# A change to a kernel

A Trainium2 kernel in Tile for eight cores. Each change is traced through the code before it is run; then its result is given, and at the end why.

## The inputs

From the reference program:

~~~python
kernel_name = 'mk_adaln_d1_jaxref_r8_d82fc0'
~~~

The reference program's inputs, by name, type and shape, before any split over the cores:

~~~text
L0_attn_x: bfloat16 [8, 1024, 128]
L0_attn_W1: bfloat16 [128, 128]
L0_attn_b1: bfloat16 [128]
L0_attn_W2: bfloat16 [128, 16]
L0_attn_b2: bfloat16 [16]
L0_attn_W3: bfloat16 [128, 16]
L0_attn_b3: bfloat16 [16]
L0_attn_Wl1: bfloat16 [128, 128]
L0_attn_bl1: bfloat16 [128]
L0_attn_Wl2: bfloat16 [128, 128]
L0_attn_bl2: bfloat16 [128]
L0_attn_Wf1: bfloat16 [256, 128]
L0_attn_bf1: bfloat16 [128]
L0_attn_Wf2: bfloat16 [128, 128]
L0_attn_bf2: bfloat16 [128]
L0_attn_state_init: bfloat16 [1, 128, 16]
L0_attn_A: bfloat16 [128, 16]
L0_ffn_W1: bfloat16 [8, 128, 512]
L0_ffn_b1: bfloat16 [8, 512]
L0_ffn_W2: bfloat16 [8, 512, 128]
L0_ffn_b2: bfloat16 [8, 128]
L0_ffn_Wr: bfloat16 [128, 8]
L0_ffn_br: bfloat16 [8]
L0_c: bfloat16 [8, 128]
L0_wmod: bfloat16 [128, 768]
~~~

## The kernel

This version passes the check below. Lines that stand in the diff are not repeated here, as marked.

~~~python
from concourse import bass, mybir
BF = mybir.dt.bfloat16
F16 = mybir.dt.float16
F32 = mybir.dt.float32
I32 = mybir.dt.int32
ACT = mybir.ActivationFunctionType
ALU = mybir.AluOpType
AX = mybir.AxisListType
ET = mybir.EngineType
NJ = 4
T = NJ * 128
# ... lines 12 to 17 stand in the diff
def run(gen):
    while True:
        try:
            next(gen)
        except StopIteration as e:
            return e.value
def weave(main, fill, ratio, skip=0):
    res = [None, None]
    alive = [True, True]
    def step(k, g):
        if alive[k]:
            try:
                next(g)
            except StopIteration as e:
                res[k], alive[k] = e.value, False
    n, acc = 0, 0.0
    while alive[0]:
        step(0, main)
        n += 1
        if n > skip:
            acc += ratio
            while acc >= 1:
                step(1, fill)
                acc -= 1
    while alive[1]:
        step(1, fill)
    return res
def kernel(tc, ins, outs):
    nc = tc.nc
    out = outs[0]
    V, S, G, PE = nc.vector, nc.scalar, nc.gpsimd, nc.tensor
    P = lambda k: ins["L0_attn_" + k]
    F = lambda k: ins["L0_ffn_" + k]
    from contextlib import ExitStack
    with ExitStack() as st:
        cp = st.enter_context(tc.sbuf_pool(name="const", bufs=1))
        wp = st.enter_context(tc.sbuf_pool(name="work", bufs=2))
# ... lines 55 to 91 stand in the diff
        b2p = cp.tile([128, 128], BF, name="b2p")
        warm = cp.tile([128, 512], F16, name="warm")
        V.memset(warm[:], 0.0)
        eps = cp.tile([128, 1], F32, name="eps")
        V.memset(eps[:], 1e-5)
        identb = cp.tile([128, 128], BF, name="identb")
        V.tensor_scalar(identb[:], io_f[:], 0.0, None, op0=ALU.is_equal)
        ident = cp.tile([128, 128], F16, name="ident")
# ... lines 100 to 106 stand in the diff
        io_j = cp.tile([128, 8], F32, name="io_j")
        G.iota(io_j[:], [[-16, 8]], base=0, channel_multiplier=1, allow_small_or_imprecise_dtypes=True)
        rev8 = cp.tile([128, 8], F32, name="rev8")
        G.iota(rev8[:], [[-1, 8]], base=8, channel_multiplier=0, allow_small_or_imprecise_dtypes=True)
        rev_p = cp.tile([128, 1], F32, name="rev_p")
        G.iota(rev_p[:], [[0, 1]], base=8, channel_multiplier=-1, allow_small_or_imprecise_dtypes=True)
        def ln_stats(src, tag):
            bs = wp.tile([128, NJ, 6], F32, name="bs" + tag, tag="bs")
            mv = wp.tile([128, NJ, 2], F32, name="mv" + tag, tag="mv")
            for j in range(NJ):
                V.bn_stats(bs[:, j, :], src[:, j, :])
            for j in range(NJ):
                V.bn_aggr(mv[:, j, :], bs[:, j, :])
            return mv
        def ln_rstd(mv, tag):
            lv = wp.tile([128, NJ], F32, name="lv" + tag, tag="lv")
            S.activation(lv[:], mv[:, :, 1], ACT.Ln, bias=eps[:])
            r = wp.tile([128, NJ], F32, name="r" + tag, tag="ln_r")
            S.activation(r[:], lv[:], ACT.Exp, scale=-0.5)
            return r
        def ln_apply(src, dst, mv, r, j):
# ... lines 128 to 179 stand in the diff
        H = cp.tile([128, 16, 8], F16, name="H")
        sgn = cp.tile([128, 16], F32, name="sgn")
        Zn = cp.tile([128, 128, 16], BF, name="Zn")
        Znf = Zn[:].rearrange("k j n -> k (j n)")
        W2rep = cp.tile([128, 128], BF, name="W2rep")
        W3rep = cp.tile([128, 128], BF, name="W3rep")
        na = cp.tile([128, 16], BF, name="na")
        def consts_z():
            a1 = cp.tile([128, 16], BF, name="a1")
            V.tensor_scalar(a1[:], A[:], -1.0, None, op0=ALU.mult)
            V.tensor_tensor(na[:], a1[:], A[:], op=ALU.min)
            for q in range(4):
                sl = slice(q * 32, q * 32 + 32)
                G.tensor_tensor(Zn[:, sl, :], identb[:, sl].unsqueeze(2).to_broadcast([128, 32, 16]),
                                na[:].unsqueeze(1).to_broadcast([128, 32, 16]), op=ALU.mult)
        def consts_w():
            G.tensor_copy(W3rep[:].rearrange("k (a n) -> k a n", a=8), W3a[:].unsqueeze(1).to_broadcast([128, 8, 16]))
            G.tensor_copy(W2rep[:].rearrange("k (a n) -> k a n", a=8), W2a[:].unsqueeze(1).to_broadcast([128, 8, 16]))
        def consts_g():
# ... lines 199 to 204 stand in the diff
            mj0 = cp.tile([128, 8], F32, name="mj0")
            V.tensor_scalar(mj0[:], io_j[:], 0.0, None, op0=ALU.is_ge)
            maskj = cp.tile([128, 8], F32, name="maskj")
            V.scalar_tensor_tensor(maskj[:], io_j[:], 15.0, mj0[:], op0=ALU.is_le, op1=ALU.mult)
            yield
            gsg = cp.tile([128, 256], F32, name="gsg")
            V.tensor_scalar(gsg[:], gps[:, 0:256], 0.0, 2.0, op0=ALU.is_ge, op1=ALU.mult)
            gab = cp.tile([128, 256], F32, name="gab")
            V.scalar_tensor_tensor(gab[:], gsg[:], -1.0, gps[:, 0:256], op0=ALU.add, op1=ALU.mult)
            V.tensor_scalar(gab[:], gab[:], 0.25, None, op0=ALU.max)
            V.scalar_tensor_tensor(gg[:], gsg[:], -1.0, gab[:], op0=ALU.add, op1=ALU.mult)
            yield
            V.tensor_tensor(diag_ga[:], ident[:], ga_bc, op=ALU.mult)
            Hm = cp.tile([128, 16, 8], F32, name="Hm")
            V.tensor_tensor(Hm[:], h0T[:].unsqueeze(2).to_broadcast([128, 16, 8]),
# ... lines 220 to 341 stand in the diff
            mv = ln_stats(x2, "b")
            yield
            r = ln_rstd(mv, "b")
            yield
# ... lines 346 to 357 stand in the diff
                          skip_group_check=True)
            yield
            lg = wp.tile([128, NJ, 8], F32, name="lg")
            V.tensor_tensor(lg[:], lp[:, 0:NJ * 8].rearrange("p (j e) -> p j e", j=NJ),
                            br[:].unsqueeze(1).to_broadcast([128, NJ, 8]), op=ALU.add)
            mx = wp.tile([128, NJ], F32, name="mx")
            V.tensor_reduce(mx[:], lg[:], axis=AX.X, op=ALU.max)
            V.tensor_tensor(lg[:], lg[:], mx[:].unsqueeze(2).to_broadcast([128, NJ, 8]), op=ALU.subtract)
            w8 = wp.tile([128, NJ, 8], F32, name="w8")
            V.scalar_tensor_tensor(w8[:], lg[:], 0.0, rev8[:].unsqueeze(1).to_broadcast([128, NJ, 8]),
# ... lines 368 to 390 stand in the diff
        def gate_of(lg):
            u = wp.tile([128, NJ, 8], F32, name="u")
            S.activation(u[:], lg[:], ACT.Tanh, scale=0.5)
            d = wp.tile([128, NJ, 8], F32, name="ud")
            V.tensor_scalar(d[:], u[:], -1.0, 1.0, op0=ALU.mult, op1=ALU.add)
            V.reciprocal(d[:], d[:])
            V.scalar_tensor_tensor(d[:], u[:], 1.0, d[:], op0=ALU.add, op1=ALU.mult)
            gate = wp.tile([128, NJ], F32, name="gate")
            V.tensor_reduce(gate[:], d[:], axis=AX.X, op=ALU.add)
            V.reciprocal(gate[:], gate[:])
# ... lines 401 to 410 stand in the diff
            zs = [pp.tile([128, T], F32, name="z", tag="z", bufs=3) for _ in range(2)]
            for h in range(2):
# ... lines 413 to 429 stand in the diff
                t = l2_tile(j, hid, oh, ohT, gate, x2, ob)
                next(t)
                if prev is not None:
                    run(prev)
                prev = t
                yield
            run(prev)
            yield
        def exchange(i, ob):
            every = cp.tile([128, 8, NJ * 128], BF, name=f"every{i}")
            with tc.collective(replica_groups=[list(range(8))], shared_outs=[every[:]], sems=1) as cc_:
                (recv,) = cc_.sems
                inc = cc_.remote_dma_broadcast_einops(every[:], ob[:].rearrange("p j d -> p (j d)"), remote_sem=recv,
                                                      repeat="R p f -> S p R f")
                cc_.wait_inc(recv, inc, acquire=[every[:]])
            for r in range(8):
                (nc.sync, nc.scalar)[r % 2].dma_start(
                    out=out[r, :, :].rearrange("(p j) d -> p j d", j=8)[:, i * NJ:(i + 1) * NJ, :],
                    in_=every[:, r, :].rearrange("p (j d) -> p j d", j=NJ))
        consts_z()
        consts_w()
        G.memset(b1p[:], 0.0)
        G.memset(b2p[:], 0.0)
        W1s = load("W1s", F("W1")[:, :, :].rearrange("e k f -> k e f"), [128, 8, 512], nc.sync)
# ... lines 454 to 503 stand in the diff
        obB = wp.tile([128, NJ, 128], BF, name="ob")
        run(l2(hidB, rtB[2], rtB[3], gateB, rtB[0], obB))
        exchange(1, obB)
~~~

## The check

Each version is built for the chip and then run in the instruction-level simulator with its race detector on. The run must end, and the outputs must be finite and agree with the reference within bounds. A version can fail by a data race, a semaphore race, a deadlock, NaN or inf, wrong values, a read of memory that it has not written, or a refusal by the build. The simulator fills memory that was never written with NaN and refuses most reads of bytes that still belong to an earlier tile. Tile gives a tile its slot at its first write; tiles of one tag take their slots in the order in which the code first writes them, while other ready work may be reordered; a deadlock over slots is found when the kernel is built.

## Change 1, to the kernel above

~~~diff
--- before.py
+++ after.py
@@ -12,6 +12,7 @@
 TH = T // 2
 POOL_PAIRS = (0, 2, 3, 5, 6)
 MASK_POOL = (5, 6, 7)
+MASK_ORDER = (5, 0, 6, 1, 2, 7, 3, 4)
 def input_shard_spec():
     m = ("core_a", "core_b", "hbm")
     return {"L0_attn_x": (m, None, None), "L0_c": (m, None)}
@@ -55,37 +56,38 @@
         pp = st.enter_context(tc.psum_pool(name="ps", bufs=1))
         st.enter_context(tc.manual_schedule(engines={ET.PE, ET.Activation, ET.DVE, ET.Pool, ET.SP}))
         def mm_tile(dt=F32, name="mm"):
-            return pp.tile([128, 512], dt, name=name, tag="mm", bufs=4)
+            return pp.tile([128, 512], dt, name=name, tag="mm", bufs=3)
         def load(name, ap, shape, eng, dt=BF):
             t = cp.tile(shape, dt, name="w_" + name)
             eng.dma_start(out=t[:], in_=ap)
             return t
+        colh = cp.tile([128, 6], BF, name="colh")
+        nc.scalar.dma_start(out=colh[:, 0:1], in_=ins["L0_c"][:, :].rearrange("o k -> k o"))
+        S.preload_act_table_set("natural_log_exp_and_others")
+        for i, k in enumerate(("bl1", "bl2", "bf1", "bf2", "b1")):
+            nc.scalar.dma_start(out=colh[:, 1 + i:2 + i], in_=P(k)[:].unsqueeze(1))
         xt_ = cp.tile([128, 8, 128], BF, name="x_in")
         xv = P("x")[0, :, :].rearrange("(p j) d -> p j d", j=8)
         nc.sync.dma_start(out=xt_[:, 0:4, :], in_=xv[:, 0:4, :])
-        rows = cp.tile([8, 128], BF, name="rows")
-        nc.scalar.dma_start(out=rows[0:1, :], in_=ins["L0_c"][:, :])
-        S.preload_act_table_set("natural_log_exp_and_others")
-        for i, k in enumerate(("bl1", "bl2", "bf1", "bf2", "b1")):
-            nc.sync.dma_start(out=rows[1 + i:2 + i, :], in_=P(k)[:].unsqueeze(0))
-        for i, k in ((6, "b2"), (7, "b3")):
+        wmod = load("wmod", ins["L0_wmod"][:, :], [128, 768], nc.sync)
+        Wl1 = load("Wl1", P("Wl1")[:, :], [128, 128], nc.sync)
+        W1a = load("W1a", P("W1")[:, :], [128, 128], nc.sync)
+        Wf2 = load("Wf2", P("Wf2")[:, :], [128, 128], nc.sync)
+        Wl2 = load("Wl2", P("Wl2")[:, :], [128, 128], nc.sync)
+        Wf1 = load("Wf1", P("Wf1")[:, :].rearrange("(a k) h -> k a h", a=2), [128, 2, 128], nc.sync)
+        nc.sync.dma_start(out=xt_[:, 4:8, :], in_=xv[:, 4:8, :])
+        io_f = cp.tile([128, 128], F32, name="io_f")
+        G.iota(io_f[:], [[1, 128]], base=0, channel_multiplier=-1, allow_small_or_imprecise_dtypes=True)
+        A = load("A", P("A")[:, :], [128, 16], nc.gpsimd)
+        Ar = load("Ar", P("A")[:, :].rearrange("(c e) n -> c (e n)", e=8), [16, 128], nc.gpsimd)
+        h0r = load("h0", P("state_init")[0, :, :].rearrange("(c e) n -> c (e n)", e=8), [16, 128], nc.gpsimd)
+        W3a = load("W3a", P("W3")[:, :], [128, 16], nc.gpsimd)
+        W2a = load("W2a", P("W2")[:, :], [128, 16], nc.gpsimd)
+        rows = cp.tile([2, 128], BF, name="rows")
+        for i, k in enumerate(("b2", "b3")):
             nc.sync.dma_start(
                 out=rows[i:i + 1, :].rearrange("o (a n) -> o a n", a=8),
                 in_=P(k)[:].unsqueeze(0).unsqueeze(0).to_broadcast([1, 8, 16]))
-        io_f = cp.tile([128, 128], F32, name="io_f")
-        G.iota(io_f[:], [[1, 128]], base=0, channel_multiplier=-1, allow_small_or_imprecise_dtypes=True)
-        wmod = load("wmod", ins["L0_wmod"][:, :], [128, 768], nc.gpsimd)
-        A = load("A", P("A")[:, :], [128, 16], nc.gpsimd)
-        Ar = load("Ar", P("A")[:, :].rearrange("(c e) n -> c (e n)", e=8), [16, 128], nc.gpsimd)
-        h0r = load("h0", P("state_init")[0, :, :].rearrange("(c e) n -> c (e n)", e=8), [16, 128], nc.gpsimd)
-        Wl1 = load("Wl1", P("Wl1")[:, :], [128, 128], nc.sync)
-        Wl2 = load("Wl2", P("Wl2")[:, :], [128, 128], nc.sync)
-        Wf1 = load("Wf1", P("Wf1")[:, :].rearrange("(a k) h -> k a h", a=2), [128, 2, 128], nc.sync)
-        Wf2 = load("Wf2", P("Wf2")[:, :], [128, 128], nc.sync)
-        W1a = load("W1a", P("W1")[:, :], [128, 128], nc.sync)
-        W3a = load("W3a", P("W3")[:, :], [128, 16], nc.sync)
-        W2a = load("W2a", P("W2")[:, :], [128, 16], nc.sync)
-        nc.sync.dma_start(out=xt_[:, 4:8, :], in_=xv[:, 4:8, :])
         Wr = load("Wr", F("Wr")[:, :], [128, 8], nc.sync)
         br = load("br", F("br")[:].unsqueeze(0).to_broadcast([128, 8]), [128, 8], nc.sync)
         b1p = cp.tile([128, 512], BF, name="b1p")
@@ -100,7 +102,7 @@
         V.tensor_scalar(ident[:], io_f[:], 0.0, None, op0=ALU.is_equal)
         eighth = cp.tile([128, 128], F16, name="eighth")
         V.memset(eighth[:], 0.125)
-        wps = mm_tile(F32, "wps")
+        wps = pp.tile([128, 512], F32, name="wps", tag="po", bufs=2)
         def heat(n):
             for _ in range(n):
                 PE.matmul(wps[:], lhsT=warm[:, 0:128], rhs=warm[:], start=True, stop=True)
@@ -128,52 +130,59 @@
             V.tensor_scalar(dst[:, j, :], src[:, j, :], mv[:, j, 0:1], r[:, j:j + 1],
                             op0=ALU.subtract, op1=ALU.mult)
         HV = [slice(0, TH), slice(TH, T)]
-        def evac(dst, ps, bias, relu, split):
-            parts = HV if split else [slice(0, T)]
-            for k, h in enumerate(parts):
+        class Ps:
+            def __init__(self, split, dt=F32):
+                self.t = [mm_tile(dt)]
+                if split:
+                    self.t.append(pp.tile([128, T], dt, name="z2", tag="z", bufs=3))
+                self.parts = HV if split else [slice(0, T)]
+            def items(self):
+                return [(k, t[:, 0:h.stop - h.start], h) for k, (t, h) in enumerate(zip(self.t, self.parts))]
+        def evac(dst, ps, bias, relu):
+            for k, t, h in ps.items():
                 if k == 1:
-                    S.activation(dst[:, h], ps[:, h], ACT.Relu if relu else ACT.Identity, bias=bias)
+                    S.activation(dst[:, h], t, ACT.Relu if relu else ACT.Identity, bias=bias)
                 elif relu:
-                    V.tensor_scalar(dst[:, h], ps[:, h], bias, 0.0, op0=ALU.add, op1=ALU.max)
+                    V.tensor_scalar(dst[:, h], t, bias, 0.0, op0=ALU.add, op1=ALU.max)
                 else:
-                    V.tensor_scalar(dst[:, h], ps[:, h], bias, None, op0=ALU.add)
-        def mm(ps, lhsT, rhs, split, start=True, stop=True):
-            for k, h in enumerate(HV if split else [slice(0, T)]):
-                PE.matmul(ps[:, h], lhsT=lhsT, rhs=rhs[:, h], start=start and k == 0, stop=stop, skip_group_check=True)
-        heat(5)
-        cps = mm_tile(BF, "cps")
-        PE.transpose(cps[:, 0:8], rows[:], identb[0:8, 0:8])
-        PE.transpose(cps[:, 16:32], Ar[:], identb[0:16, 0:16])
-        PE.transpose(cps[:, 32:48], h0r[:], identb[0:16, 0:16])
+                    V.tensor_scalar(dst[:, h], t, bias, None, op0=ALU.add)
+        def mm(ps, lhsT, rhs, start=True, stop=True):
+            for k, t, h in ps.items():
+                PE.matmul(t, lhsT=lhsT, rhs=rhs[:, h], start=start, stop=stop)
+        heat(9)
         xi0 = xt_[:, 0:NJ, :]
-        mvA = ln_stats(xi0, "a0")
-        rA = ln_rstd(mvA, "a0")
-        xnA = wp.tile([128, NJ, 128], F16, name="xnA", tag="xn")
-        for j in range(NJ):
-            ln_apply(xi0, xnA, mvA, rA, j)
         col = cp.tile([128, 8], F32, name="col")
-        V.tensor_copy(col[:], cps[:, 0:8])
-        cc, bl1, bl2, bf1, bf2, b1c, b2c, b3c = [col[:, i:i + 1] for i in range(8)]
+        V.tensor_copy(col[:, 0:1], colh[:, 0:1])
+        cc, bl1, bl2, bf1, bf2, b1r, b2c, b3c = [col[:, i:i + 1] for i in range(8)]
         ce = cp.tile([128, 1], F32, name="ce")
         V.tensor_scalar(ce[:], cc, -1.0, 80.0, op0=ALU.mult, op1=ALU.min)
         S.activation(ce[:], ce[:], ACT.Exp)
+        mvA = ln_stats(xi0, "a0")
+        rA = ln_rstd(mvA, "a0")
         S.preload_act_table_set("exp_and_others")
         V.tensor_scalar(ce[:], ce[:], 1.0, None, op0=ALU.add)
         V.reciprocal(ce[:], ce[:])
         silu = cp.tile([128, 128], F16, name="silu")
         V.tensor_tensor(silu[:], ce[:].to_broadcast([128, 128]), cc.to_broadcast([128, 128]), op=ALU.mult)
-        heat(2)
         mps = mm_tile(F32, "mps")
         for k, m in enumerate((0, 1, 3, 4)):
             PE.matmul(mps[:, k:k + 1], lhsT=wmod[:, m * 128:(m + 1) * 128], rhs=silu[:, 0:1], start=True, stop=True,
                       skip_group_check=True)
-        tpA = mm_tile(F16, "tp")
+        xnA = wp.tile([128, NJ, 128], F16, name="xnA", tag="xn")
         for j in range(NJ):
-            PE.transpose(tpA[:, j * 128:(j + 1) * 128], xnA[:, j, :], ident[:])
+            ln_apply(xi0, xnA, mvA, rA, j)
+        tpA = Ps(True, F16)
+        for j in range(NJ):
+            PE.transpose(tpA.t[j // 2][:, (j % 2) * 128:(j % 2) * 128 + 128], xnA[:, j, :], ident[:])
         modc = cp.tile([128, 2, 2], F32, name="modc")
-        V.tensor_copy(modc[:].rearrange("p a b -> p (a b)"), mps[:, 0:4])
-        V.tensor_scalar(modc[:, :, 1], modc[:, :, 1], 1.0, None, op0=ALU.add)
+        S.activation(modc[:, :, 0], mps[:, 0:4:2], ACT.Copy)
+        S.activation(modc[:, :, 1], mps[:, 1:4:2], ACT.Identity, bias=1.0)
         sa, ca1, sb, cb1 = modc[:, 0, 0:1], modc[:, 0, 1:2], modc[:, 1, 0:1], modc[:, 1, 1:2]
+        wT = mm_tile(BF, "wT")
+        PE.transpose(wT[:, 0:128], Wf2[:], identb[:])
+        Wf2T = cp.tile([128, 128], BF, name="Wf2T")
+        W21 = cp.tile([128, 128], F16, name="W21")
+        b1c = cp.tile([128, 1], F32, name="b1c")
         gg = cp.tile([128, 256], F32, name="gg")
         ga_bc, gb_bc = gg[:, 0:128], gg[:, 128:256]
         diag_ga = cp.tile([128, 128], F16, name="diag_ga")
@@ -199,6 +208,11 @@
             gps = mm_tile(F32, "gps")
             PE.matmul(gps[:, 0:128], lhsT=silu[:], rhs=wmod[:, 256:384], start=True, stop=True, skip_group_check=True)
             PE.matmul(gps[:, 128:256], lhsT=silu[:], rhs=wmod[:, 640:768], start=True, stop=True, skip_group_check=True)
+            cps = mm_tile(BF, "cps")
+            PE.transpose(cps[:, 16:32], Ar[:], identb[0:16, 0:16])
+            PE.transpose(cps[:, 32:48], h0r[:], identb[0:16, 0:16])
+            PE.transpose(cps[:, 48:50], rows[:], identb[0:2, 0:2])
+            V.tensor_copy(col[:, 6:8], cps[:, 48:50])
             V.tensor_scalar(sgn[:], cps[:, 16:32], 0.0, 4.0, op0=ALU.is_lt, op1=ALU.mult)
             h0T = cp.tile([128, 16], F32, name="h0T")
             V.tensor_copy(h0T[:], cps[:, 32:48])
@@ -220,122 +234,139 @@
                             maskj[:].unsqueeze(1).to_broadcast([128, 16, 8]), op=ALU.mult)
             V.tensor_tensor(H[:], Hm[:], ga_bc.rearrange("p (c j) -> p c j", c=16), op=ALU.mult)
             yield
-        def modulate(dst, tp, scale, bias, split):
-            for k, h in enumerate(HV if split else [slice(0, T)]):
+        def modulate(dst, tp, scale, bias):
+            for k, t, h in tp.items():
                 if k == 1:
-                    S.activation(dst[:, h], tp[:, h], ACT.Identity, bias=bias, scale=scale)
+                    S.activation(dst[:, h], t, ACT.Identity, bias=bias, scale=scale)
                 else:
-                    V.tensor_scalar(dst[:, h], tp[:, h], scale, bias, op0=ALU.mult, op1=ALU.add)
+                    V.tensor_scalar(dst[:, h], t, scale, bias, op0=ALU.mult, op1=ALU.add)
         def front(tp, split, table):
             hT = wp.tile([128, T], F16, name="hT")
-            modulate(hT, tp, ca1, sa, split)
-            yield
-            ps = mm_tile()
-            mm(ps, Wl1[:], hT, split)
-            psf = mm_tile(F32, "psf")
-            mm(psf, Wf1[:, 0, :], hT, split, True, False)
+            modulate(hT, tp, ca1, sa)
+            if split:
+                V.tensor_copy(col[:, 1:6], colh[:, 1:6])
+                S.activation(Wf2T[:], wT[:, 0:128], ACT.Copy)
+            yield
+            ps = Ps(split)
+            mm(ps, Wl1[:], hT)
+            psf = Ps(split)
+            mm(psf, Wf1[:, 0, :], hT, True, False)
             l1 = wp.tile([128, T], F16, name="l1")
-            evac(l1, ps, bl1, True, split)
-            yield
-            ps = mm_tile()
-            mm(ps, Wl2[:], l1, split)
+            evac(l1, ps, bl1, True)
+            yield
+            ps = Ps(split)
+            mm(ps, Wl2[:], l1)
             l2 = wp.tile([128, T], F16, name="l2")
             if table:
-                S.activation(l2[:], ps[:], ACT.Tanh, bias=bl2)
+                for k, t, h in ps.items():
+                    S.activation(l2[:, h], t, ACT.Tanh, bias=bl2)
                 S.preload_act_table_set("natural_log_exp_and_others")
             else:
                 yt = wp.tile([128, T], F32, name="yt")
-                V.tensor_scalar(yt[:], ps[:], bl2, 40.0, op0=ALU.add, op1=ALU.min)
+                V.tensor_scalar(yt[:], ps.t[0][:], bl2, 40.0, op0=ALU.add, op1=ALU.min)
                 yield
                 S.activation(yt[:], yt[:], ACT.Exp, scale=2.0)
-                yield
-                V.tensor_scalar(yt[:], yt[:], 1.0, None, op0=ALU.add)
-                V.reciprocal(yt[:], yt[:])
+                S.activation(yt[:], yt[:], ACT.Ln, bias=1.0)
+                yield
+                S.activation(yt[:], yt[:], ACT.Exp, scale=-1.0)
                 V.tensor_scalar(l2[:], yt[:], -2.0, 1.0, op0=ALU.mult, op1=ALU.add)
-            yield
-            for h in (HV if split else [slice(0, T)]):
-                PE.matmul(psf[:, h], lhsT=Wf1[:, 1, :], rhs=l2[:, h], start=False, stop=True, skip_group_check=True)
+            if split:
+                w21 = mm_tile(F32, "w21")
+                PE.matmul(w21[:, 0:128], lhsT=Wf2T[:], rhs=W1a[:], start=True, stop=True)
+                b21 = mm_tile(F32, "b21")
+                PE.matmul(b21[:, 0:1], lhsT=W1a[:], rhs=colh[:, 4:5], start=True, stop=True)
+                V.tensor_copy(W21[:], w21[:, 0:128])
+                V.tensor_tensor(b1c[:], b21[:, 0:1], b1r, op=ALU.add)
+            yield
+            mm(psf, Wf1[:, 1, :], l2, False, True)
             f1 = wp.tile([128, T], F16, name="f1")
-            evac(f1, psf, bf1, True, split)
-            yield
-            ps = mm_tile()
-            mm(ps, Wf2[:], f1, split)
-            xt = wp.tile([128, T], F16, name="xt")
-            evac(xt, ps, bf2, False, split)
-            yield
-            ps = mm_tile()
-            mm(ps, W1a[:], xt, split)
+            evac(f1, psf, bf1, True)
+            yield
+            ps = Ps(split)
+            mm(ps, W21[:], f1)
             yc = wp.tile([128, T], F32, name="yc")
             ex = wp.tile([128, T], F32, name="ex")
             de = wp.tile([128, T], F16, name="de")
-            parts = HV if split else [slice(0, T)]
-            for h in parts:
-                V.tensor_scalar(yc[:, h], ps[:, h], b1c, 30.0, op0=ALU.add, op1=ALU.min)
+            for k, t, h in ps.items():
+                V.tensor_scalar(yc[:, h], t, b1c[:], 30.0, op0=ALU.add, op1=ALU.min)
             if not split:
                 yield
-            for h in parts:
+            for k, t, h in ps.items():
                 S.activation(ex[:, h], yc[:, h], ACT.Exp)
-            for h in parts:
+            for k, t, h in ps.items():
                 S.activation(yc[:, h], ex[:, h], ACT.Ln, bias=1.0)
+            psx = mm_tile(F32, "psx")
+            PE.matmul(psx[:], lhsT=Wf2[:], rhs=f1[:], start=True, stop=True)
             if not split:
                 yield
-            for h in parts:
-                V.scalar_tensor_tensor(de[:, h], ps[:, h], b1c, yc[:, h], op0=ALU.add, op1=ALU.max)
-            psc = mm_tile()
-            mm(psc, W3rep[:], xt, False)
-            psb = mm_tile()
-            mm(psb, W2rep[:], xt, False)
-            Cr = wp.tile([128, T], F16, name="Cr")
+            for k, t, h in ps.items():
+                V.scalar_tensor_tensor(de[:, h], t, b1c[:], yc[:, h], op0=ALU.add, op1=ALU.max)
+            xt = wp.tile([128, T], F16, name="xt")
+            V.tensor_scalar(xt[:], psx[:], bf2, None, op0=ALU.add)
+            yield
+            return de, xt
+        def front_q(i, box):
+            de, xt = box["f"][i]
+            psc = mm_tile(F32, "psc")
+            PE.matmul(psc[:], lhsT=W3rep[:], rhs=xt[:], start=True, stop=True)
+            psb = mm_tile(F32, "psb")
+            PE.matmul(psb[:], lhsT=W2rep[:], rhs=xt[:], start=True, stop=True)
+            Cr = box["C"][i] = wp.tile([128, T], F16, name="Cr")
             V.tensor_scalar(Cr[:], psc[:], b3c, None, op0=ALU.add)
             yield
-            return de, Cr, xt, psb
-        def front_q(de, Cr, xt, psb):
+            CB = wp.tile([128, T], F16, name="CB")
+            V.scalar_tensor_tensor(CB[:], psb[:], b2c, Cr[:], op0=ALU.add, op1=ALU.mult)
+            yield
+            pcb = mm_tile(F32, "pcb")
+            PE.matmul(pcb[:], lhsT=eighth[:], rhs=CB[:], start=True, stop=True)
             q = wp.tile([128, T], F16, name="q")
             V.tensor_tensor(q[:], xt[:], de[:], op=ALU.mult)
-            CB = wp.tile([128, T], F16, name="CB")
-            V.scalar_tensor_tensor(CB[:], psb[:], b2c, Cr[:], op0=ALU.add, op1=ALU.mult)
-            yield
-            pcb = mm_tile()
-            PE.matmul(pcb[:], lhsT=eighth[:], rhs=CB[:], start=True, stop=True)
-            qc = wp.tile([128, T], F16, name="qc")
+            qc = box["q"][i] = wp.tile([128, T], F16, name="qc")
             V.tensor_tensor(qc[:], pcb[:], q[:], op=ALU.mult)
             yield
-            return qc
-        def attention(de, Cr, qc_box):
-            po = pp.tile([128, NJ, 128], F32, name="po", tag="po", bufs=1)
-            Es, gs, gcs = {}, {}, {}
-            def outs_(p):
+        def attention(box):
+            po, Es, gs, gcs = {}, {}, {}, {}
+            def outs_(q):
+                i, p = divmod(q, 8)
+                if p == 0:
+                    po[i] = pp.tile([128, NJ, 128], F32, name="po", tag="po", bufs=2)
                 for s in range(2):
                     c = p * 2 + s
                     for j in range(NJ):
-                        PE.matmul(po[:, j, c * 8:(c + 1) * 8], lhsT=gcs[p][:, s, j * 128:(j + 1) * 128],
+                        PE.matmul(po[i][:, j, c * 8:(c + 1) * 8], lhsT=gcs[q][:, s, j * 128:(j + 1) * 128],
                                   rhs=H[:, c, :], start=(c == 0 and j == 0), stop=False, skip_group_check=True)
-            for p in range(8 + 3):
-                if p < 8:
-                    E = Es[p] = wp.tile([128, 2, T], F16, name="E", bufs=3)
+                if p == 7:
+                    for j in range(NJ):
+                        PE.matmul(po[i][:, j, :], lhsT=box["q"][i][:, j * 128:(j + 1) * 128], rhs=diag_ga[:],
+                                  start=False, stop=True, skip_group_check=True)
+                    box["po"][i] = po[i]
+            for q in range(16 + 3):
+                if q < 16:
+                    i, p = divmod(q, 8)
+                    while box["f"][i] is None:
+                        yield
+                    de = box["f"][i][0]
+                    E = Es[q] = wp.tile([128, 2, T], F16, name="E", bufs=3)
                     for s in range(2):
                         c = p * 2 + s
                         z = pp.tile([128, T], F32, name="z", tag="z", bufs=3)
                         PE.matmul(z[:], lhsT=Znf[:, c * 128:(c + 1) * 128], rhs=de[:], start=True, stop=True)
                         S.activation(E[:, s, :], z[:], ACT.Exp)
-                if 1 <= p <= 8:
-                    g = gs[p - 1] = wp.tile([128, 2, T], F16, name="g", bufs=3)
-                    S.activation(g[:], Es[p - 1][:], ACT.Exp, scale=-1.0, bias=1.0)
+                yield
+                if 1 <= q <= 16:
+                    i, p = divmod(q - 1, 8)
+                    g = gs[q - 1] = wp.tile([128, 2, T], F16, name="g", bufs=3)
+                    S.activation(g[:], Es[q - 1][:], ACT.Exp, scale=-1.0, bias=1.0)
                     for s in range(2):
-                        c = (p - 1) * 2 + s
+                        c = p * 2 + s
                         V.tensor_scalar(g[:, s, :], g[:, s, :], sgn[:, c:c + 1], None, op0=ALU.min)
-                    V.tensor_tensor(g[:], g[:], Es[p - 1][:], op=ALU.max)
-                    gc = gcs[p - 1] = wp.tile([128, 2, T], F16, name="gc", bufs=4)
-                    eng = G if (p - 1) in POOL_PAIRS else V
-                    eng.tensor_tensor(gc[:], g[:], Cr[:].unsqueeze(1).to_broadcast([128, 2, T]), op=ALU.mult)
-                if p >= 3:
-                    outs_(p - 3)
-                yield
-            qc = qc_box[0]
-            for j in range(NJ):
-                PE.matmul(po[:, j, :], lhsT=qc[:, j * 128:(j + 1) * 128], rhs=diag_ga[:],
-                          start=False, stop=True, skip_group_check=True)
-            return po
+                    V.tensor_tensor(g[:], g[:], Es[q - 1][:], op=ALU.max)
+                    gc = gcs[q - 1] = wp.tile([128, 2, T], F16, name="gc", bufs=4)
+                    eng = G if p in POOL_PAIRS else V
+                    eng.tensor_tensor(gc[:], g[:], box["C"][i][:].unsqueeze(1).to_broadcast([128, 2, T]), op=ALU.mult)
+                if q >= 3:
+                    outs_(q - 3)
+                yield
         def route(i, po):
             x2 = wp.tile([128, NJ, 128], F32, name="x2")
             V.tensor_tensor(x2[:], po[:], xt_[:, i * NJ:(i + 1) * NJ, :], op=ALU.add)
@@ -346,12 +377,13 @@
             xn = wp.tile([128, NJ, 128], F16, name="xn2", tag="xn")
             for j in range(NJ):
                 ln_apply(x2, xn, mv, r, j)
-            tp = mm_tile(F16, "tp")
-            for j in range(NJ):
-                PE.transpose(tp[:, j * 128:(j + 1) * 128], xn[:, j, :], ident[:])
-            yield
+            yield
+            tp = Ps(False, F16)
+            for j in range(NJ):
+                PE.transpose(tp.t[0][:, j * 128:(j + 1) * 128], xn[:, j, :], ident[:])
             h2T = wp.tile([128, T], F16, name="h2T")
-            modulate(h2T, tp, cb1, sb, False)
+            modulate(h2T, tp, cb1, sb)
+            yield
             lp = mm_tile(F32, "lp")
             for j in range(NJ):
                 PE.matmul(lp[:, j * 8:(j + 1) * 8], lhsT=h2T[:, j * 128:(j + 1) * 128], rhs=Wr[:], start=True, stop=True,
@@ -368,23 +400,23 @@
                                    op0=ALU.is_ge, op1=ALU.mult)
             lab = wp.tile([128, NJ], F16, name="lab")
             V.tensor_reduce(lab[:], w8[:], axis=AX.X, op=ALU.max)
+            yield
             bp = mm_tile(F32, "bp")
             for j in range(NJ):
                 PE.matmul(bp[:, j * 128:(j + 1) * 128], lhsT=lab[:, j:j + 1].to_broadcast([128, 128]), rhs=ident[:],
                           start=True, stop=True, skip_group_check=True)
-            yield
             lrow = wp.tile([128, T], F16, name="lrow")
             V.tensor_copy(lrow[:], bp[:])
             hm = wp.tile([128, 8, T], F16, name="hm")
-            for e in range(8):
+            for n, e in enumerate(MASK_ORDER):
                 mk = wp.tile([128, T], F16, name="mk", bufs=4)
                 V.tensor_scalar(mk[:], lrow[:], float(8 - e), None, op0=ALU.is_equal)
                 (G if e in MASK_POOL else V).tensor_tensor(hm[:, e, :], mk[:], h2T[:], op=ALU.mult)
-                if e % 2:
+                if n % 2:
                     yield
             ohT = wp.tile([128, T], F16, name="ohT")
             V.tensor_scalar(ohT[:], lrow[:], rev_p[:], None, op0=ALU.is_equal)
-            oh = wp.tile([128, NJ, 8], F16, name="oh")
+            oh = wp.tile([128, NJ, 8], F32, name="oh")
             V.tensor_tensor(oh[:], w8[:], lab[:].unsqueeze(2).to_broadcast([128, NJ, 8]), op=ALU.is_equal)
             yield
             return x2, lg, oh, ohT, hm
@@ -401,10 +433,13 @@
             return gate
         def l1_mm(f, ohT, hm):
             lp = mm_tile(F32, "l1p")
-            for e in range(8):
+            for n, e in enumerate((0, 1, 2, 3, 4, 5, 6, 7)):
                 PE.matmul(lp[:], lhsT=W1s[:, e, :].rearrange("k (n c) -> k c n", c=4)[:, f, :], rhs=hm[:, e, :],
-                          start=(e == 0), stop=False)
+                          start=(n == 0), stop=False)
+                if n % 3 == 2:
+                    yield
             PE.matmul(lp[:], lhsT=b1p[:].rearrange("k (n c) -> k c n", c=4)[:, f, :], rhs=ohT[:], start=False, stop=True)
+            yield
             return lp
         def l2_tile(j, hid, oh, ohT, gate, x2, ob):
             zm = wp.tile([128, 8, 128], F16, name="zm", bufs=3)
@@ -413,17 +448,21 @@
                 for f in range(4):
                     PE.matmul(zs[h][:].rearrange("p (e d) -> p e d", e=4), lhsT=hid[:, f, j * 128:(j + 1) * 128],
                               rhs=W2s[:, h * 4:(h + 1) * 4, f * 128:(f + 1) * 128], start=(f == 0), stop=(f == 3))
-                V.tensor_tensor(zm[:, h * 4:(h + 1) * 4, :], zs[h][:].rearrange("p (e d) -> p e d", e=4),
-                                oh[:, j, h * 4:(h + 1) * 4].unsqueeze(2).to_broadcast([128, 4, 128]), op=ALU.mult)
-            yield
-            rp = pp.tile([128, NJ, 128], F32, name="po", tag="po", bufs=1)
+                zv = zs[h][:].rearrange("p (e d) -> p e d", e=4)
+                if h == 0:
+                    V.tensor_tensor(zm[:, 0:4, :], zv, oh[:, j, 0:4].unsqueeze(2).to_broadcast([128, 4, 128]), op=ALU.mult)
+                else:
+                    for e in range(4):
+                        S.activation(zm[:, 4 + e, :], zv[:, e, :], ACT.Copy, scale=oh[:, j, 4 + e:5 + e])
+            yield
+            rp = pp.tile([128, NJ, 128], F32, name="po", tag="po", bufs=2)
             o = rp[:, 0, :]
             PE.matmul(o, lhsT=ohT[:, j * 128:(j + 1) * 128], rhs=b2p[:], start=True, stop=False)
             for e in range(8):
                 PE.matmul(o, lhsT=ident[:], rhs=zm[:, e, :], start=False, stop=(e == 7))
             o1 = wp.tile([128, 128], F32, name="o1")
             V.scalar_tensor_tensor(o1[:], o, gate[:, j:j + 1], gb_bc, op0=ALU.mult, op1=ALU.mult)
-            V.tensor_tensor(ob[:, j, :], o1[:], x2[:, j, :], op=ALU.add)
+            G.tensor_tensor(ob[:, j, :], o1[:], x2[:, j, :], op=ALU.add)
         def l2(hid, oh, ohT, gate, x2, ob):
             prev = None
             for j in range(NJ):
@@ -454,50 +493,54 @@
         W2s = load("W2s", F("W2")[:, :, :].rearrange("e (k c) d -> k e (c d)", c=4), [128, 8, 512], nc.sync)
         nc.sync.dma_start(out=b1p[0:8, :], in_=F("b1")[:, :])
         nc.sync.dma_start(out=b2p[0:8, :], in_=F("b2")[:, :])
-        fa, _ = weave(front(tpA, True, True), consts_g(), 0.5)
-        de, Cr, xt, psb = fa
-        boxA, boxB = [None], [None]
-        def fill_a():
-            boxA[0] = yield from front_q(*fa)
-            xi = xt_[:, NJ:2 * NJ, :]
-            mv = ln_stats(xi, "a1")
-            yield
-            r = ln_rstd(mv, "a1")
-            yield
-            xn = wp.tile([128, NJ, 128], F16, name="xnB", tag="xn")
-            for j in range(NJ):
-                ln_apply(xi, xn, mv, r, j)
-            tp = mm_tile(F16, "tp")
-            for j in range(NJ):
-                PE.transpose(tp[:, j * 128:(j + 1) * 128], xn[:, j, :], ident[:])
-            yield
-            fb = yield from front(tp, False, False)
-            boxB[0] = yield from front_q(*fb)
-            return fb
-        poA, fb = weave(attention(de, Cr, boxA), fill_a(), 1.6, 1)
-        def fill_b():
-            rt = yield from route(0, poA)
+        box = {"f": [None, None], "C": [None, None], "q": [None, None], "po": [None, None]}
+        cg = consts_g()
+        fa = front(tpA, True, True)
+        for _ in range(4):
+            next(fa)
+            heat(1)
+        next(cg)
+        xiB = xt_[:, NJ:2 * NJ, :]
+        mvB = ln_stats(xiB, "a1")
+        next(fa)
+        rB = ln_rstd(mvB, "a1")
+        box["f"][0] = run(fa)
+        xnB = wp.tile([128, NJ, 128], F16, name="xnB", tag="xn")
+        for j in range(NJ):
+            ln_apply(xiB, xnB, mvB, rB, j)
+        def fill():
+            yield from front_q(0, box)
+            yield from cg
+            tp = Ps(False, F16)
+            for j in range(NJ):
+                PE.transpose(tp.t[0][:, j * 128:(j + 1) * 128], xnB[:, j, :], ident[:])
+            box["f"][1] = yield from front(tp, False, False)
+            yield from front_q(1, box)
+            while box["po"][0] is None:
+                yield
+            rt = yield from route(0, box["po"][0])
             pre = []
             for f in range(3):
-                pre.append(l1_mm(f, rt[3], rt[4]))
-                yield
+                pre.append((yield from l1_mm(f, rt[3], rt[4])))
             return rt, pre
-        poB, (rtA, preA) = weave(attention(fb[0], fb[1], boxB), fill_b(), 1.4)
-        S_r = route(1, poB)
+        _, (rtA, preA) = weave(attention(box), fill(), 1)
+        S_r = route(1, box["po"][1])
         next(S_r)
         next(S_r)
         hidA = wp.tile([128, 4, T], F16, name="hid")
         S.preload_act_table_set("gelu_and_others")
         for f in range(3):
             S.activation(hidA[:, f, :], preA[f][:], ACT.Gelu)
-        lp3 = l1_mm(3, rtA[3], rtA[4])
+        next(S_r)
+        lp3 = run(l1_mm(3, rtA[3], rtA[4]))
         S.activation(hidA[:, 3, :], lp3[:], ACT.Gelu)
+        next(S_r)
         gateA = gate_of(rtA[1])
         obA = wp.tile([128, NJ, 128], BF, name="ob")
         _, rtB = weave(l2(hidA, rtA[2], rtA[3], gateA, rtA[0], obA), S_r, 2.0)
         hidB = wp.tile([128, 4, T], F16, name="hid")
         for f in range(4):
-            lp = l1_mm(f, rtB[3], rtB[4])
+            lp = run(l1_mm(f, rtB[3], rtB[4]))
             S.activation(hidB[:, f, :], lp[:], ACT.Gelu)
         gateB = gate_of(rtB[1])
         exchange(0, obA)
~~~

### Trace

1. The diff, hunk by hunk.
 - `MASK_ORDER` is a new permutation of 0..7.
 - Tag "mm" goes from 4 to 3 buffers. The loads are reordered. `colh` [128,6] is new and `rows` shrinks to [2,128].
 - `wps` moves to tag "po", which becomes 2 buffers.
 - `Ps` puts the second column half of a split stage in a tile of tag "z". `evac`, `mm` and `modulate` go through `items()`.
 - The prologue reads `colh`, `modc` is written by ScalarE, and `wT`, `Wf2T`, `W21`, `b1c` are new.
 - `cps` moves into `consts_g`.
 - `front` uses the fused `W21`, and tanh of block B becomes Exp/Ln/Exp. `front_q` and `attention` work through `box`, with attention running over 16 pairs.
 - `route` has moved yields, the new mask order and an F32 `oh`.
 - `l1_mm` yields. `l2_tile` uses ScalarE Copy with a scale operand and a GpSimd add.
 - The driver is rewritten.

2. PSUM total. Tags "mm" 3, "z" 3 and "po" 2 give 8 banks, and each tile is at most 512 fp32, one bank. The Trainium skill's PSUM page gives 8 banks of 2 KiB per partition. The total fits exactly.

3. Fused algebra. `PE.transpose(wT[:, 0:128], Wf2[:], identb[:])` yields Wf2 transposed. `lhsT=Wf2T[:], rhs=W1a[:]` then gives Wf2·W1a. The old chain was W1a.T·(Wf2.T·f1 + bf2) + b1, which equals (Wf2·W1a).T·f1 + W1a.T·bf2 + b1. The `colh` columns are 0 c, 1 bl1, 2 bl2, 3 bf1, 4 bf2, 5 b1, so `rhs=colh[:, 4:5]` is bf2 and `b1r` (col 5) is b1. Both match. `W21` and `b1c` are in the const pool, written in A's third stage and read by both blocks later.

4. Who writes `col`? Column 0 is copied before `ce`. Columns 1:6 are copied in `front`'s first stage under `if split`, before `evac(l1, ps, bl1, True)`. Columns 6:8 come from `cps[:, 48:50]`, where `rows[0]` is b2 and `rows[1]` is b3. That copy is in the first `next(cg)`, and `b3c` is first read in `front_q(0)` after it. The transpose output starts at an even 2-byte column with an even count, so its pairs are whole words as the PSUM page wants. No byte is read unwritten.

5. `modc`. `mps` columns 0..3 hold m = 0, 1, 3, 4. `mps[:, 0:4:2]` takes 0 and 2 into `modc[:, :, 0]`. `mps[:, 1:4:2]` takes 1 and 3, plus 1.0, into `modc[:, :, 1]`. These are the same values as before.

6. Slots of "mm" in block A, three at a time. `mps`, `tpA.t[0]` and `wT` fill them.
 - The Wl1 `ps` needs `mps` freed, which the two `modc` activations do earlier.
 - `psf` needs `tpA` freed, done by `modulate`. The Wl2 `ps` needs `wT` freed, done by the `Wf2T` copy in stage 1.
 - `w21` takes the Wl1 slot after `evac`. `b21` needs the Wl2 slot, freed by Tanh, which is issued before it. `psf` stays live, so the count is 3.
 - After four `next(fa)`, `w21`, `b21` and `psf` are all read. `next(cg)` takes `gps` and `cps`, and `cps` is fully read within that stage.
 - The fifth `next(fa)` takes `ps` and `psx` beside the live `gps`: 3.
 - `front_q(0)` takes `psc` and `psb` beside `gps`: 3. `pcb` comes after both are freed.

 Every wait points to an instruction earlier in the program.

7. Stage count. With `split` true, `front` yields after modulate, l1, l2/W21, f1 and xt: five. Four calls in the loop, one after `next(cg)`, then `run(fa)` collects `return de, xt`. The inner yields of the non-split path are skipped. The counts agree.

8. Tag "z" in A. `tpA.t[1]`, then `ps.t[1]` and `psf.t[1]`, fill three. The Wl2 half reuses the slot that `modulate` read. Only `psf.t[1]` lives across stages, until `evac(f1, ...)`. Is every half consistent? `items()` slices each tile `0:256`, the transposes go to `tpA.t[j // 2]` at offset 0 or 128, and `rhs[:, h]` picks the right half. `start=start` on each part is right because each part has its own bank.

9. Weave of `attention(box)` and `fill()` at ratio 1. Main step 2q+1 emits E of pair q, and step 2q+2 emits g, gc and `outs_(q - 3)`. Fill step 1 writes Cr, 2 CB, 3 qc, 4 `gg`, 5 `diag_ga` and `H`.
 - Pair 0's gc is at main step 4, after Cr. `outs_(0)` is at main step 8, after `H`.
 - At q=8 attention goes on only once `box["f"][1]` is set. Fill sets it and runs into `front_q(1, box)` in the same step, so `C[1]` exists too.
 - Fill spins for `box["po"][0]`, which `outs_(7)` sets at q=10, after `f[1]`. `q[1]` is ready before `outs_(15)` at q=18.

 Can the two generators wait on each other? Fill's first wait comes after it has supplied `f[1]`, so no.

10. Rolling SBUF tags. E (3) is read one pair later. gc of pair k is allocated at iteration k+1 and consumed at k+3, so at most three are live of 4. `C`, `de`, `xt` and `qc` have two generations in two buffers. `mk` (4) frees by earlier multiplies.

11. Tag "po". `wps` last appears in the fourth `heat(1)`. `po[0]` takes the second slot and `po[1]` takes that of `wps`. The first `rp` needs `po[0]` read by `route(0)`. The second needs `po[1]` read, done by the first `next(S_r)`. Each first matmul clears its bank (`c == 0 and j == 0`), and the later columns then overwrite on cleared bits.

12. The three held `preA` tiles use all of "mm". Does `route(1)` ask for a fourth early? Its first two steps are x2/statistics and rstd; the third, after the Gelus, only forms `xn`. `lp3` is issued after the three `ACT.Gelu` reads, and `tp` comes in the fourth step. Inside `fill` the earlier `lp` and `bp` are read by `lg` and `lrow`. The tight count holds.

13. Activation tables. `rA` and `ce`'s Exp precede `preload_act_table_set("exp_and_others")`; Tanh follows; the log/exp set returns before `rB`. B's Exp, Ln(1+x) and Exp(-x) stay in that set and give 1/(1+e^2y), so 1 − 2/(1+e^2y) is tanh. The second `next(S_r)`, which needs Ln, precedes the Gelu preload. Copy is in every set, by the skill's ScalarE page.

14. New operands. `scale=oh[:, j, 4 + e:5 + e]` is a per-partition F32 column, and `oh` became F32. The ScalarE page allows a pointer scale. `G.tensor_tensor(ob..., o1[:], x2...)` touches only SBUF, so the ban on GpSimd in PSUM is met. `b1c` adds one PSUM and one SBUF input. The `colh` loads use 2-byte runs, slow, but each element is named once. Whether the builder objects to such runs is not shown; the last dimension has size 1.

15. Mask order and `l1_mm`. All eight `hm` planes are written before `route` returns. Matmul groups cut by yields own their banks, so interleaved PE work cannot clear their bits.

16. Forecast. No fault was found. The riskiest new access is the third held `l1p` tile against three "mm" buffers, and it is closed by the Gelu reads standing before `lp3` and before the fourth `next(S_r)`. Residual doubt lies in the Copy scale operand, the column DMAs, and rounding in the F16 `W21`. The version should pass.

Verdict before the run: it passes the check (chance of passing: 83 in 100).

### Result

The version passed the check.

## Why change 1 passed

A near version read memory that it had not written, or went out of bounds:

~~~text
concourse.bass_interp.WorkerFailure: Worker process crashed during simulation: 1 (exit code 1), 2 (exit code 1), 3 (exit code 1), 4 (exit code 1), 5 (exit code 1), 6 (exit code 1), 7 (exit code 1), 8 (exit code 1)
Worker 1 raised RuntimeError: Attempt to read data for sbuf tensor col_175 (id: 33) accessed memory that's uninitialized
(The other workers' errors are in this exception's `raised`, and on stderr.)
~~~

From that version to this one:

~~~diff
--- before.py
+++ after.py
@@ -500,4 +500,5 @@
             next(fa)
             heat(1)
+        next(cg)
         xiB = xt_[:, NJ:2 * NJ, :]
         mvB = ln_stats(xiB, "a1")
~~~

In straight Tile code like this kernel's, with no run-time loop, a read can get its data only from writes that the code traces before it, so `col[:, 6:8]` must be written by an earlier traced instruction than its first reader. The only writer is `V.tensor_copy(col[:, 6:8], cps[:, 48:50])`, in the first stage of `consts_g`. The first readers are in `front_q(0, box)`: `Cr` uses `b3c` (column 7), then `CB` uses `b2c` (column 6).

`fill()` traces `yield from front_q(0, box)` before `yield from cg`. Left to `fill()` alone, both columns would be read before they are written. Tile tracks accesses in traced order, so it would see only a later write and would add no wait for the data. The line `next(cg)`, after the loop over `next(fa)`, runs that stage first.

The near version lacks exactly that line. Its message names the uninitialised SBUF tensor `col_175`; the instruction is not named, and the `b3c` read in `Cr` is likely the first. Columns 0 and 1:6 are written earlier, in the prologue and in `front`.

The kernel before the change copied all eight columns at once with `V.tensor_copy(col[:], cps[:, 0:8])`, before `front`, so it did not depend on this order. The rule is the code's traced order together with the check's ban on unwritten reads. A chip run of the near version was not run.

The trace in hindsight. Step 4 decided it: it places the copy of columns 6:8 "in the first `next(cg)`" and the first read of `b3c` "in `front_q(0)` after it". Step 9 agrees: the resumed `cg` there delivers only `gg`, then `diag_ga` and `H`. Recounted: 3+3+2 banks, five `front` yields, `outs_(0)` at main step 8, `outs_(15)` at q=18. 

Step 16 ranked the three held `l1p` tiles as riskiest, while the near run broke at `col`. The pass settles its builder doubts on the column DMAs and the Copy scale operand, and the F16 `W21` rounding within the check's bounds. The lines of `consts_g` and `route` that the listing skips all stand in the diff, and the diff adds to those of `consts_g` the copy into `col[:, 6:8]`.

To carry over. When a constant written by one early copy is split so that some columns are filled inside a generator, find the first traced read of each column and confirm that the driver advances that generator's writing stage before it.
